# Gated delta-rule attention, then capacity-limited mixture of experts and normalisation

A Trainium2 kernel in raw Bass, and a series of changes to it. Each change is traced through the code, then its result is given.

The kernel runs five phases in sequence: gates, delta-rule attention, mixing with expert routing, the experts, and a weighted combine with a final normalisation. From the attention phase on, each phase describes its work as ops in a `Queue`, and `slot_list` interleaves the ops of several streams into one in-order program per engine. Streams lag each other by whole tiles, so each loop body finishes tiles that an earlier body began, and a last pass emits the ops with negative tile numbers. Each pair of stream and engine has one counting semaphore, preset to two bodies' worth of increments, and each DMA has its own semaphore per slot, which starts at 0. `emit` turns each name in `after` into a wait on such a count, unless an earlier wait of the same body already covers it, and `stores_done` makes the sync engine wait for a phase's last stores.

## The inputs

The reference program's inputs, by name, type and shape:

~~~text
L0_attn_x: float32 [2, 2048, 256]
L0_attn_Wq: float32 [1024, 256]
L0_attn_Wk: float32 [1024, 256]
L0_attn_Wv: float32 [1024, 256]
L0_attn_Wo: float32 [256, 1024]
L0_attn_Wg: float32 [16, 256]
L0_attn_Wb: float32 [16, 256]
L0_attn_cq_w: float32 [1024, 1, 4]
L0_attn_cq_b: float32 [1024]
L0_attn_ck_w: float32 [1024, 1, 4]
L0_attn_ck_b: float32 [1024]
L0_attn_cv_w: float32 [1024, 1, 4]
L0_attn_cv_b: float32 [1024]
L0_ffn_gate_w: float32 [64, 256]
L0_ffn_gate_b: float32 [64]
L0_ffn_w1: float32 [64, 176, 256]
L0_ffn_w2: float32 [64, 256, 176]
L0_ffn_w3: float32 [64, 176, 256]
L0_ffn_ws1: float32 [352, 256]
L0_ffn_ws2: float32 [256, 352]
L0_ffn_ws3: float32 [352, 256]
~~~

## The kernel

This version passes the check below. Parts that the changes do not touch are left out, as marked.

~~~python
from contextlib import ExitStack
import concourse.bass as bass
from concourse import mybir
F32 = mybir.dt.float32
I32 = mybir.dt.int32
U32 = mybir.dt.uint32
ALU = mybir.AluOpType
ACT = mybir.ActivationFunctionType
AX = mybir.AxisListType
NB, T, D = 2, 2048, 256
H, HD = 16, 64
NPAIR = H // 2
NT = T // 128
NTOK = NB * T
NTILE = NB * NT
C = 64
TAPS = 4
E, K, CAP, I = 64, 6, 128, 176
SI = 2 * I
NSLOT = E * CAP
EPS = 1e-5
NEG = -1e30
BIG = 3e38
C_ID, C_INCL, C_SUF, C_MASK, C_STRICT, C_ONES, C_FLAG, C_TOK, C_EBASE, C_END = 0, 128, 256, 384, 448, 576, 704, 720, 721, 785
def view(t, offset, *dims, parts=None):
    row = t[:, :].ap[0][0] if len(t.shape) == 2 else t[tuple([slice(None)] * len(t.shape))].ap[0][0]
    first, count = parts or (0, t.shape[0])
    return bass.AP(t, first * row + offset, [[row, count], *[list(d) for d in dims]])
class Queue:
    BEFORE = 2
    def __init__(self, nc, ctx, tag, tiles, split):
        self.split = split
        self.nc, self.ctx, self.tag, self.U = nc, ctx, tag, tiles
        self.lists, self.names, self.sems, self.per = {}, {}, {}, {}
        self.waits = ctx.enter_context(nc.semaphore(f"{tag}_waits"))
    def sem(self, key):
        if key not in self.sems:
            self.sems[key] = self.ctx.enter_context(self.nc.semaphore(f"{self.tag}_{key}"))
            self.per[key] = 0
        return self.sems[key]
    def before(self, key):
        return self.BEFORE if key[1] == "_" else 0
    def op(self, stream, slot, tile, eng, name, fn, after=(), cost=1.0, dma=False):
        key = f"{name}{tile % self.U}" if dma else f"{stream}_{eng}"
        self.sem(key)
        inc = 16 if dma else 1
        self.per[key] += inc
        self.lists.setdefault((stream, slot), []).append((eng, fn, tile, tuple(after), key, inc, cost))
        if name:
            self.names[(name, tile % self.U)] = (key, self.per[key], tile)
    def slot_list(self, slot, eng, streams):
        items = []
        for s, stream in enumerate(streams):
            ops = self.lists.get((stream, slot), [])
            total, at = sum(x[-1] for x in ops), 0.0
            for n, x in enumerate(ops):
                if x[0] == eng:
                    items.append(((at + x[-1] / 2) / total, s, n, x[1:]))
                at += x[-1]
        return [x[3] for x in sorted(items, key=lambda x: x[:3])]
    def emit(self, eng, handle, streams, c, keep=lambda tile: True):
        waited = {}
        for slot in range(self.U):
            for fn, tile, after, key, inc, _ in self.slot_list(slot, eng, streams):
                if not keep(tile):
                    continue
                guard = False
                for ref in after:
                    name, _, back = ref.partition("-")
                    wanted = tile - int(back or 0)
                    sem_key, count, at = self.names[(name, wanted % self.U)]
                    bodies = (at - wanted) // self.U
                    assert bodies in (0, 1), (ref, tile, at)
                    if any(waited.get((sem_key, b), 0) >= (count if b == bodies else 1) for b in range(bodies + 1)):
                        continue
                    guard = True
                    waited[(sem_key, bodies)] = count
                    value = c.body * self.per[sem_key] + ((self.before(sem_key) - bodies) * self.per[sem_key] + count)
                    handle.wait_ge(self.sems[sem_key], value)
                if guard and eng in self.split:
                    handle.sem_inc(self.waits, 1)
                fn(handle, c).then_inc(self.sems[key], inc)
class Place:
    def __init__(self, pair, group, groups):
        self.pair, self.group = pair, group
        self.body = pair * groups + group
def gates_phase(nc, a, s):
    sem = s.sem
    with ExitStack() as own:
        gz = own.enter_context(nc.sbuf_tensor("gz", [128, NTILE, 32], F32))
        ga = own.enter_context(nc.sbuf_tensor("ga", [128, NTILE * 32], F32))
        ge = own.enter_context(nc.sbuf_tensor("ge", [128, NTILE * 32], F32))
        wgb = own.enter_context(nc.sbuf_tensor("wgb", [128, 2, 32], F32))
        xs = [own.enter_context(nc.sbuf_tensor(f"xs{i}", [128, 2, 512], F32)) for i in range(2)]
        rows = own.enter_context(nc.sbuf_tensor("rows", [128, 4, 128], F32))
        erows = own.enter_context(nc.sbuf_tensor("erows", [128, 4, 128], F32))
        pz = [own.enter_context(nc.psum_tensor(f"pz{i}", [128, 512], F32)) for i in range(2)]
        pg = own.enter_context(nc.psum_tensor("pg", [128, 512], F32))
        ps = own.enter_context(nc.psum_tensor("ps", [128, 512], F32))
        pr = own.enter_context(nc.psum_tensor("pr", [128, 512], F32))
# ... lines 101 to 125 left out
        def _(pe):
            pe.wait_ge(d_c, 16)
            pe.wait_ge(d_w, 16)
            pe.sem_inc(mm, 16)
            with pe.Fori(0, 4) as q:
                for i in range(2):
# ... lines 132 to 146 left out
        def _(ve):
            ve.sem_inc(ev, 2)
            with ve.Fori(0, 4) as q:
                for i in range(2):
# ... lines 151 to 172 left out
        def _(ac):
            ac.wait_ge(dve, 2)
            ac.activation(ge[:, :], ga[:, :], ACT.Exp, scale=-1.0).then_inc(act, 1)
            ac.wait_ge(act, 1)
            ac.activation(ge[:, :], ge[:, :], ACT.Ln, bias=1.0).then_inc(act, 1)
            ac.wait_ge(dve, 6)
            ac.activation(s.kd[:, :, :], s.kd[:, :, :], ACT.Exp).then_inc(act, 1)
            ac.wait_ge(dve, 7)
            ac.activation(view(erows, 0, (1, 512)), view(rows, 0, (1, 512)), ACT.Exp).then_inc(act, 1)
class Memory:
    pass
def softless_rstd(op, name, dst, mv, eps, minus_half, after):
    op("pool", f"{name}_eps", lambda e, c: e.tensor_scalar(dst[:, :], mv[:, 1:2], EPS, None, ALU.add), after, .3)
    op("pool", name, lambda e, c: e.tensor_tensor(dst[:, :], dst[:, :], minus_half[:, :], ALU.pow), (f"{name}_eps",), .3)
def loops(nc, own, Q, streams, outer, inner, finish=None):
    block = own.enter_context(nc.Block())
    def program(eng):
        def _(handle):
            with handle.Fori(0, outer) as i:
                with handle.Fori(0, inner) as j:
                    Q.emit(eng, handle, streams, Place(i, j, inner))
            Q.emit(eng, handle, streams, Place(outer, 0, inner), keep=lambda tile: tile < 0)
            if finish:
                finish(eng, handle)
        return _
    for eng, on in (("pe", block.tensor), ("dve", block.vector), ("act", block.scalar),
                    ("pool", block.gpsimd), ("sp", block.sync)):
        on(program(eng))
def stores_done(Q, bodies, *names):
    def finish(eng, handle):
        if eng == "sp":
            for name in names:
                for k in range(Q.U):
                    key = f"{name}{k}"
                    late = Q.per[key] if Q.names[(name, k)][2] < 0 else 0
                    handle.wait_ge(Q.sems[key], bodies * Q.per[key] + late)
    return finish
def start_queue(nc, Q, fills, more=lambda ve, sem, done: done, loads=()):
    with ExitStack() as own:
        filled = own.enter_context(nc.semaphore(f"{Q.tag}_filled"))
        loaded = own.enter_context(nc.semaphore(f"{Q.tag}_loaded"))
        block = own.enter_context(nc.Block())
        @block.sync
        def _(sp):
            for dst, src in loads:
                sp.dma_start(dst, src).then_inc(loaded, 16)
            if loads:
                sp.wait_ge(loaded, 16 * len(loads))
        @block.vector
        def _(ve):
            for dst, value in fills:
                ve.memset(dst, value).then_inc(filled, 1)
            ve.wait_ge(filled, len(fills))
            ve.wait_ge(filled, more(ve, filled, len(fills)))
            for key, per in Q.per.items():
                if Q.before(key):
                    ve.sem_inc(Q.sems[key], Q.before(key) * per)
U = 4
LAG_B, LAG_C = 1, 2
def half(i):
    return (64 * i, 64)
def delta_phase(nc, a, s):
    with ExitStack() as own:
        def sb(name, cols):
            return own.enter_context(nc.sbuf_tensor(f"delta_{name}", [128, cols], F32))
        def many(name, cols):
            return [sb(f"{name}{i}", cols) for i in range(U)]
        BH = 4 * C
        w = sb("w", 2 * 3 * 128)
        cw = sb("cw", 3 * (TAPS + 1))
        hist = sb("hist", 3 * NB * 131)
        y = sb("y", 3 * NB * 128)
        kv = many("kv", 2 * NB * 128)
        sq = sb("sq", NB * 128)
        norm2 = sb("norm2", 4)
        rnorm = sb("rnorm", 4)
        kh = sb("kh", NB * 128)
        kp = many("kp", NB * 128)
# ... lines 251 to 264 left out
        S = sb("S", NB * C)
        def bank(n, banks=1):
            return own.enter_context(nc.psum_tensor(f"delta_{n}", [128, 512 * banks], F32))
# ... lines 268 to 270 left out
        Q = Queue(nc, own, "dl", U, ("pe", "pool"))
        ident = s.const[:, C_ID:C_ID + 128]
        QKV = ((1, "k"), (2, "v"), (0, "q"))
        def projected(m):
            return p_b[:, 0:256] if m == 0 else p_a[:, 256 * (m - 1):256 * m]
        for k in range(U):
            def op(eng, name, fn, after=(), cost=1.0, k=k, **kw):
                Q.op("A", k, k, eng, name, fn, after, cost, **kw)
            last = (f"-{U}",)
            if k == 0:
                op("sp", "W", lambda e, c: e.dma_start(w[:, :], a["wqkv"][bass.ds(c.pair, 1), :, :].rearrange(
                    "a p n -> (a p) n")), ("proj_q-1",), dma=True)
                op("sp", "CW", lambda e, c: e.dma_start(cw[:, :], a["cw"][bass.ds(c.pair, 1), :, :].rearrange(
                    "a p n -> (a p) n")), ("conv_q0-1", "conv_v0-1"), dma=True)
            op("sp", "R", lambda e, c, k=k: e.dma_start(
# ... lines 286 to 291 left out
                        [[0, 64], [128, 4], [1, C]])), ("exp-2",), dma=True)
            for h in range(2):
                op("sp", f"EG{h}", lambda e, c, k=k, h=h: e.dma_start(
                    view(eg[k], 1, (C + 1, 4), (1, C), parts=half(h)),
                    bass.AP(s.eg_rows, (c.group * U + k) * (NPAIR * 512) + c.pair * 512 + h * 256,
                            [[0, 64], [C, 4], [1, C]])), (f"S1-{U}",), dma=True)
            for m, n in QKV:
                for ch in range(2):
                    op("pe", f"proj_{n}" if ch else None, lambda e, c, m=m, ch=ch, k=k: e.matmul(
                        projected(m), w[:, (ch * 3 + m) * 128:(ch * 3 + m) * 128 + 128],
                        s.xt[:, ch, :, bass.ds((c.group * U + k) * 128, 128)], start=(ch == 0), stop=(ch == 1)),
                        (("W",) if k == 0 else ()) + ("kk0-1", "kqd1-1", "kqd0-1", "kk1-1"), 4)
            op("dve", "carry", lambda e, c, k=k: e.tensor_scalar(
                view(hist, 0, (131, 6), (1, 3)), view(hist, 128, (131, 6), (1, 3)),
                s.const[:, bass.ds(c.group * U + (C_FLAG + k), 1)], None, ALU.mult),
                ("conv_q0-1", "conv_k0-1", "conv_v0-1"), .3)
            filled = {"k": "proj_v", "v": "proj_v", "q": "proj_q"}
            users = {"k": "trk-1", "v": "trv-1", "q": "qcopy-1"}
            for m, n in QKV:
                op("act", f"hist_{n}", lambda e, c, m=m: e.activation(
                    view(hist, m * 262 + 3, (131, NB), (1, 128)),
                    projected(m).rearrange("p (b t) -> p b t", b=NB), ACT.Copy), (filled[n], "carry"))
                op("act", f"conv_{n}3", lambda e, c, m=m: e.activation(
                    y[:, m * 256:m * 256 + 256], projected(m), ACT.Identity,
                    bias=cw[:, m * 5 + 4:m * 5 + 5], scale=cw[:, m * 5 + 3:m * 5 + 4]),
                    (filled[n], users[n]) + (("CW",) if k == 0 else ()))
            for tap in (2, 1, 0):
                for m, n in QKV:
                    ym = view(y, m * 256, (128, NB), (1, 128))
                    op("dve", f"conv_{n}{tap}", lambda e, c, m=m, tap=tap, ym=ym: e.scalar_tensor_tensor(
                        ym, view(hist, m * 262 + tap, (131, NB), (1, 128)),
                        cw[:, m * 5 + tap:m * 5 + tap + 1], ym, ALU.mult, ALU.add),
                        (f"hist_{n}", f"conv_{n}{tap + 1}"))
            for m, n in QKV[:2]:
                for b in range(NB):
                    op("pe", f"tr{n}" if b else None, lambda e, c, m=m, b=b: e.transpose(
                        p_t[:, (m - 1) * 256 + b * 128:(m - 1) * 256 + b * 128 + 128],
                        y[:, m * 256 + b * 128:m * 256 + b * 128 + 128], ident), (f"conv_{n}0", "khT-1"))
            op("act", "kv", lambda e, c, k=k: e.activation(kv[k][:, :], p_t[:, :], ACT.Copy),
               ("trk", "trv", f"r1-{U}"), 2)
            op("pool", "sq", lambda e, c, k=k: e.tensor_tensor(sq[:, :], kv[k][:, 0:256], kv[k][:, 0:256], ALU.mult),
               ("kv", "ss-1"))
            op("dve", "ss", lambda e, c: e.tensor_reduce(
                norm2[:, :], sq[:, :].rearrange("p (g d) -> p g d", d=HD), AX.X, ALU.add), ("sq", "rnorm-1"))
            op("pool", "clip", lambda e, c: e.tensor_scalar(norm2[:, :], norm2[:, :], 1e-24, None, ALU.max), ("ss",), .3)
            op("pool", "rnorm", lambda e, c: e.tensor_tensor(
                rnorm[:, :], norm2[:, :], view(s.minus_half, 0, (0, 4)), ALU.pow), ("clip", "kh-1"))
# ... lines 339 to 345 left out
            for b in range(NB):
                op("pe", "trh" if b else None, lambda e, c, b=b: e.transpose(
                    p_t[:, b * 128:b * 128 + 128], kh[:, b * 128:b * 128 + 128], ident), ("kh", "kv"))
            op("act", "khT", lambda e, c: e.activation(kq[:, 0:256], p_t[:, 0:256], ACT.Copy),
               ("trh", "ga1-1", "kqg-1"))
            op("dve", "qcopy", lambda e, c: e.tensor_copy(kq[:, 256:512], y[:, 0:256]),
# ... lines 352 to 378 left out
        for slot in range(U):
            tile = slot - LAG_B
            k = tile % U
            def op(eng, name, fn, after=(), cost=1.0, slot=slot, tile=tile):
                Q.op("B", slot, tile, eng, name, fn, after, cost)
            def products(name, dst, off, lhs, rhs, after):
                for g in range(4):
                    for ch in range(2):
                        op("pe", name if g + ch == 4 else None, lambda e, c, g=g, ch=ch: e.matmul(
                            view(dst, off + g * C, (1, C), parts=half(ch)), lhs(g, ch), rhs(g, ch),
                            start=True, stop=True), after)
# ... lines 390 to 394 left out
            products("M1", p_n, BH, lambda g, ch, k=k: view(kk[k], g * C, (1, C), parts=half(ch)),
                     lambda g, ch: view(s.const, C_ID + 64 * ch, (1, C), parts=half(ch)), ("kk0", "kk1", "m32-1"))
            op("act", "m1", lambda e, c: e.activation(mk[:, :], p_n[:, BH:2 * BH], ACT.Copy), ("M1", "X32-1"))
            op("dve", "n1", lambda e, c, n_all=n_all, kk_all=kk_all: e.tensor_copy(n_all, kk_all),
               ("kk0", "kk1", "X32-1"))
            op("dve", "x1", lambda e, c, x_all=x_all, kk_all=kk_all: e.tensor_tensor(
                x_all, view(eye, 0, (0, 4), (1, C)), kk_all, ALU.subtract), ("tt-1",))
            for p in (2, 4, 8, 16, 32):
# ... lines 403 to 406 left out
                if p < 32:
                    op("dve", f"n{p}", lambda e, c, n_all=n_all: e.tensor_copy(
                        n_all, view(p_n, 0, (C, 4), (1, C))), (f"N{p}", f"M{p}"))
                op("act", f"m{p}", lambda e, c: e.activation(mk[:, :], p_n[:, BH:2 * BH], ACT.Copy),
                   (f"M{p}",) + ((f"X{q}", f"n{p}") if 2 < p < 32 else (f"X{q}",) if p == 32 else ("n2",)))
                products(f"X{p}", p_x, 0, transposed, product, (f"m{p}", f"x{q}"))
# ... lines 413 to 416 left out
        for slot in range(U):
            tile = slot - LAG_C
            k = tile % U
            def op(eng, name, fn, after=(), cost=1.0, slot=slot, tile=tile, **kw):
                Q.op("C", slot, tile, eng, name, fn, after, cost, **kw)
# ... lines 422 to 424 left out
            for ch in range(2):
# ... lines 426 to 448 left out
                op("act", f"U{ch}", lambda e, c, ch=ch: e.activation(
                    view(u, 0, (1, BH), parts=half(ch)), view(p_ks, 128, (1, BH), parts=half(ch)), ACT.Copy),
                    (f"u{ch}", f"oU{ch}-1"))
                for b in range(NB):
# ... lines 453 to 463 left out
                for b in range(NB):
                    for h in range(2):
                        op("pe", f"oU{ch}" if b + h == 2 else None, lambda e, c, b=b, h=h, ch=ch, k=k: e.matmul(
# ... lines 467 to 469 left out
                            start=False, stop=(ch == 1 and b == 1), skip_group_check=True), ("kqd0", "kqd1"))
            op("act", "out", lambda e, c, k=k: e.activation(o[k % 2][:, :], p_o[:, 0:256], ACT.Copy, scale=HD ** -0.5),
               ("oU1", "OUT-2"))
            op("sp", "OUT", lambda e, c, slot=slot, k=k: e.dma_start(
                bass.AP(s.ot, (c.body * U + slot) * 128 * 256, [[256, 128], [1, 256]]), o[k % 2][:, :]),
                ("out",), dma=True)
        def more(ve, sem, done):
            for t in eg:
                ve.memset(view(t, 0, (C + 1, 4), (1, 1)), 1.0).then_inc(sem, 1)
            for i in range(2):
                ve.tensor_copy(eye[64 * i:64 * i + 64, :], s.const[64 * i:64 * i + 64, 64 * i:64 * i + 64]).then_inc(sem, 1)
            return done + U + 2
# ... lines 482 to 484 left out
def mix_phase(nc, a, s):
    with ExitStack() as own:
        def sb(name, cols, dt=F32):
            return own.enter_context(nc.sbuf_tensor(f"mix_{name}", [128, cols], dt))
        def two(name, cols, dt=F32):
            return [sb(f"{name}{i}", cols, dt) for i in range(2)]
# ... lines 491 to 503 left out
        def bank(n):
            return own.enter_context(nc.psum_tensor(f"mix_{n}", [128, 512], F32))
        p_y = [bank("p_y0"), bank("p_y1")]
        p_tt, p_g, p_h1, p_h3, p_z = bank("p_tt"), bank("p_g"), bank("p_h1"), bank("p_h3"), bank("p_z")
        Q = Queue(nc, own, "mx", 2, ("dve", "pool"))
        ident = s.const[:, C_ID:C_ID + 128]
        for k in range(2):
            def op(eng, name, fn, after=(), cost=1.0, k=k, **kw):
                Q.op("P", k, k, eng, name, fn, after, cost, **kw)
# ... lines 513 to 533 left out
            for ch in range(2):
                op("pe", "x1tr" if ch else None, lambda e, c, ch=ch, k=k: e.transpose(
                    p_tt[:, ch * 128:ch * 128 + 128], x1[k][:, ch * 128:ch * 128 + 128], ident), ("x1", "x1t-1"))
            op("act", "x1t", lambda e, c, k=k: e.activation(x1t[k][:, :], p_tt[:, 0:D], ACT.Copy),
               ("x1tr", "up3-2", "logits-2"))
        for slot_ in range(2):
            tile = slot_ - 1
            k = tile % 2
            def op(eng, name, fn, after=(), cost=1.0, slot_=slot_, tile=tile, **kw):
                Q.op("R", slot_, tile, eng, name, fn, after, cost, **kw)
# ... lines 544 to 562 left out
            if tile == 0:
                op("dve", "cnt_start", lambda e, c: e.tensor_scalar(
                    cnt[:, :], cnt[:, :], s.const[:, bass.ds(c.body + C_FLAG, 1)], None, ALU.mult), ("cnt-1",))
            op("dve", "pos", lambda e, c: e.tensor_tensor(pos[:, :], p_g[:, 64:128], cnt[:, :], ALU.add),
               ("counts", "cnt_start" if tile == 0 else "cnt-1"))
            op("dve", "cnt", lambda e, c: e.tensor_tensor(cnt[:, :], p_g[:, 128:192], cnt[:, :], ALU.add), ("pos",))
            op("dve", "keep", lambda e, c: e.scalar_tensor_tensor(
                keep[:, :], pos[:, :], float(CAP), mask[:, :], ALU.is_lt, ALU.mult), ("cnt",))
            op("dve", "back", lambda e, c: e.tensor_tensor(pos[:, :], s.ebase[:, :], pos[:, :], ALU.subtract), ("keep",))
            op("dve", "val", lambda e, c: e.tensor_tensor(val[:, :], pos[:, :], keep[:, :], ALU.mult), ("back",))
            op("dve", "wk", lambda e, c: e.tensor_tensor(wk[:, :], score[:, :], keep[:, :], ALU.mult), ("val",))
            op("dve", "v8", lambda e, c: e.max(v8[:, :], val[:, :]), ("wk",))
            op("dve", "slot", lambda e, c, k=k: e.tensor_scalar(
                slot[k][:, :], v8[:, :], -1.0, float(NSLOT), ALU.mult, ALU.add), ("v8", f"SC{K - 1}-2", "SC0-2"))
            op("dve", "slot_g", lambda e, c, k=k, d=tile: e.tensor_scalar(
                view(s.gslot, (c.body * 2 + (d + 2)) * 8, (1, 8)), slot[k][:, :], float(NSLOT - 1), float(CAP), ALU.min, ALU.add), ("slot",))
            for i in range(K):
                op("dve", f"w{i}", lambda e, c, i=i: e.scalar_tensor_tensor(
                    junk[:, :], val[:, :], v8[:, i:i + 1], wk[:, :], ALU.is_equal, ALU.mult,
                    accum_out=w6[:, i:i + 1]), ("slot_g",) + ((f"w{i - 1}",) if i else ()))
            op("dve", "w6", lambda e, c, d=tile: e.tensor_copy(
                view(s.gweight, (c.body * 2 + (d + 2)) * 8, (1, K)), w6[:, 0:K]), (f"w{K - 1}",))
            op("dve", "tok", lambda e, c, k=k: e.tensor_copy(tok[k][:, :], tokf[:, :]), (f"SC{K - 1}-2",))
            op("dve", "tokf", lambda e, c: e.tensor_scalar(tokf[:, :], tokf[:, :], 128.0, None, ALU.add), ("tok",))
            for i in range(K):
                op("pool", f"SC{i}", lambda e, c, i=i, k=k: e.indirect_dma_start(
                    out=s.tok.ap(), out_offset=bass.IndirectOffsetOnAxis(ap=slot[k][:, i:i + 1], axis=0),
                    in_=tok[k][:, :], in_offset=None, bounds_check=NSLOT - 1, oob_is_err=False),
                    ("slot", "tok"), dma=True)
            for name, wt, dst in (("up1", ws1, p_h1), ("up3", ws3, p_h3)):
                for piece in range(3):
                    for ch in range(2):
                        op("pe", name if piece * 2 + ch == 5 else None,
                           lambda e, c, wt=wt, dst=dst, piece=piece, ch=ch, k=k: e.matmul(
                               dst[:, piece * 128:piece * 128 + 128],
                               wt[:, ch * SP3 + piece * 128:ch * SP3 + piece * 128 + 128],
                               x1t[k][:, ch * 128:ch * 128 + 128], start=(ch == 0), stop=(ch == 1)),
                           ("x1t", "h-1"))
# ... lines 601 to 609 left out
            op("dve", "xz", lambda e, c, k=k, d=tile: e.tensor_tensor(
                view(s.xz, (c.body * 2 + (d + 2)) * D, (1, D)), p_z[:, 0:D], x1[k][:, :], ALU.add), ("down", "x1"))
        def more(ve, sem, done):
            ve.tensor_scalar(tokf[:, :], s.const[:, C_TOK:C_TOK + 1], -128.0, None, ALU.add).then_inc(sem, 1)
            return done + 1
        start_queue(nc, Q, [(t[:, :], 0.0) for t in (*x1t, *x1, wk, val)] + [(cnt[:, :], 1e6), (m6[:, :], -BIG / 2), (biased[:, :], -BIG / 2)],
                    more, [(wo[:, :], a["wo"]), (gw[:, :], a["gw"]), (ws1[:, :], a["ws1"]), (ws3[:, :], a["ws3"]),
                           (ws2[:, :], a["ws2"]),
                           (gb[:, :], bass.AP(a["gb"].tensor, 0, [[0, 128], [1, E]])),
                           (s.tok.ap().rearrange("(p n) o -> p (n o)", p=128), a["zeros"])])
        bodies = NTILE // 2
        loops(nc, own, Q, ("P", "R"), NB, NT // 2, stores_done(Q, bodies, "X1", *[f"SC{i}" for i in range(K)]))
def expert_phase(nc, a, s):
    with ExitStack() as own:
        def sb(name, cols, dt=F32):
            return own.enter_context(nc.sbuf_tensor(f"expert_{name}", [128, cols], dt))
        def two(name, cols, dt=F32):
            return [sb(f"{name}{i}", cols, dt) for i in range(2)]
        REST = I - 128
        tokens, by_expert, as_float = sb("tokens", E, I32), sb("by_expert", CAP, I32), sb("as_float", CAP)
        idx, xb, xbt = two("idx", 1, I32), two("xb", D), two("xbt", D)
        w13, w2a, w2b = two("w13", 2 * SI), two("w2a", D), two("w2b", D)
        gate, he, het, yb = two("eg", I), two("he", I), two("het", 256), two("yb", D)
        def bank(n):
            return own.enter_context(nc.psum_tensor(f"expert_{n}", [128, 512], F32))
        p_xt, p_h, p_ht, p_yb = bank("p_xt"), [bank("p_eh0"), bank("p_eh1")], bank("p_ht"), bank("p_yb")
        Q = Queue(nc, own, "ex", 2, ("pool",))
        ident = s.const[:, C_ID:C_ID + 128]
        for k in range(2):
            def op(eng, name, fn, after=(), cost=1.0, k=k, **kw):
                Q.op("X", k, k, eng, name, fn, after, cost, **kw)
            op("sp", "W13", lambda e, c, k=k: e.dma_start(
                w13[k][:, :], a["w13"][bass.ds(c.body * 2 + k, 1), :, :].rearrange("a p n -> (a p) n")),
               ("eh-2",), dma=True)
            op("sp", "W2A", lambda e, c, k=k: e.dma_start(
                w2a[k][:, :], a["w2"][bass.ds(c.body * 2 + k, 1), 0:128, :].rearrange("a p n -> (a p) n")),
               ("edown-2",), dma=True)
            op("sp", "W2B", lambda e, c, k=k: e.dma_start(
                w2b[k][0:REST, :], a["w2"][bass.ds(c.body * 2 + k, 1), 128:I, :].rearrange("a p n -> (a p) n")),
               ("edown-2",), dma=True)
            op("dve", "idx", lambda e, c, k=k: e.tensor_copy(idx[k][:, :], tokens[:, bass.ds(c.body * 2 + k, 1)]), ("XB-2",))
            op("pool", "XB", lambda e, c, k=k: e.indirect_dma_start(
                out=xb[k][:, :], out_offset=None, in_=s.x1.ap(),
                in_offset=bass.IndirectOffsetOnAxis(ap=idx[k][:, 0:1], axis=0)), ("idx", "xbtr-2"), dma=True)
            for ch in range(2):
                op("pe", "xbtr" if ch else None, lambda e, c, ch=ch, k=k: e.transpose(
                    p_xt[:, ch * 128:ch * 128 + 128], xb[k][:, ch * 128:ch * 128 + 128], ident), ("XB", "xbt-1"))
            op("act", "xbt", lambda e, c, k=k: e.activation(xbt[k][:, :], p_xt[:, 0:D], ACT.Copy), ("xbtr", "eh-2"))
            for ch in range(2):
                op("pe", "eh" if ch else None, lambda e, c, ch=ch, k=k: e.matmul(
                    p_h[k][:, 0:SI], xbt[k][:, ch * 128:ch * 128 + 128], w13[k][:, ch * SI:ch * SI + SI],
                    start=(ch == 0), stop=(ch == 1)), ("xbt", "W13", "ehid-2"), 5)
        for slot in range(2):
            tile = slot - 1
            k = tile % 2
            def op(eng, name, fn, after=(), cost=1.0, slot=slot, tile=tile, **kw):
                Q.op("Y", slot, tile, eng, name, fn, after, cost, **kw)
# ... lines 667 to 673 left out
            op("pe", "htr", lambda e, c, k=k: e.transpose(p_ht[0:REST, 128:256], he[k][:, 128:I], ident), ("ehid",))
            op("act", None, lambda e, c, k=k: e.activation(het[k][:, 0:128], p_ht[:, 0:128], ACT.Copy), ("htr", "edown-2"))
            op("act", "het", lambda e, c, k=k: e.activation(
                het[k][0:REST, 128:256], p_ht[0:REST, 128:256], ACT.Copy), ("htr",))
            op("pe", None, lambda e, c, k=k: e.matmul(
                p_yb[:, 0:D], het[k][:, 0:128], w2a[k][:, :], start=True, stop=False), ("het", "W2A", "W2B", "yb-1"), 2)
            op("pe", "edown", lambda e, c, k=k: e.matmul(
                p_yb[:, 0:D], het[k][0:REST, 128:256], w2b[k][0:REST, :], start=False, stop=True), (), 2)
            op("dve", "yb", lambda e, c, k=k: e.tensor_copy(yb[k][:, :], p_yb[:, 0:D]), ("edown", "YB-2"))
            op("sp", "YB", lambda e, c, k=k, slot=slot: e.dma_start(
                bass.AP(s.yb, (c.body * 2 + slot) * CAP * D, [[D, 128], [1, D]]), yb[k][:, :]), ("yb",), dma=True)
        start_queue(nc, Q, [(t[:, :], 0.0) for t in (*gate, *he, *het, *w2a, *w2b, *p_h)],
                    loads=[(by_expert[0:E, :], bass.AP(s.tok, 0, [[CAP, E], [1, CAP]]))])
        turned = own.enter_context(nc.semaphore("ex_turned"))
        with nc.Block() as block:
            @block.vector
            def _(ve):
                ve.tensor_copy(as_float[0:E, :], by_expert[0:E, :]).then_inc(turned, 1)
                ve.wait_ge(turned, 2)
                ve.tensor_copy(tokens[:, :], p_ht[:, 0:E]).then_inc(turned, 1)
            @block.tensor
            def _(pe):
                pe.wait_ge(turned, 1)
                pe.transpose(p_ht[:, 0:E], as_float[0:E, :], s.const[0:E, C_ID:C_ID + E]).then_inc(turned, 1)
        loops(nc, own, Q, ("Y", "X"), 1, E // 2, stores_done(Q, E // 2, "YB"))
def combine_phase(nc, a, s, out):
    with ExitStack() as own:
        def sb(name, cols, dt=F32):
            return own.enter_context(nc.sbuf_tensor(f"combine_{name}", [128, cols], dt))
        def two(name, cols, dt=F32):
            return [sb(f"{name}{i}", cols, dt) for i in range(2)]
        idx, wt, g, acc, res = two("cidx", 8, I32), two("cw8", 8), two("g", K * D), two("acc", D), two("res", D)
        st, mv, rstd = sb("cst", 6), sb("cmv", 2), sb("crstd", 1)
        Q = Queue(nc, own, "co", 2, ("dve", "pool"))
        for k in range(2):
            def op(eng, name, fn, after=(), cost=1.0, k=k, **kw):
                Q.op("G", k, k, eng, name, fn, after, cost, **kw)
            op("dve", "idx", lambda e, c, k=k: e.tensor_copy(
                idx[k][:, :], view(s.gslot, (c.body * 2 + (k + 2)) * 8, (1, 8))), tuple(f"G{i}-2" for i in range(K)))
            op("dve", "wt", lambda e, c, k=k: e.tensor_copy(
                wt[k][:, 0:K], view(s.gweight, (c.body * 2 + (k + 2)) * 8, (1, K))), (f"acc{K - 1}-2",))
            for i in range(K):
                op("pool", f"G{i}", lambda e, c, i=i, k=k: e.indirect_dma_start(
                    out=g[k][:, i * D:i * D + D], out_offset=None, in_=s.yb.ap(),
                    in_offset=bass.IndirectOffsetOnAxis(ap=idx[k][:, i:i + 1], axis=0)), ("idx", f"acc{i}-2"), dma=True)
        for slot in range(2):
            tile = slot - 1
            k = tile % 2
            def op(eng, name, fn, after=(), cost=1.0, slot=slot, tile=tile, **kw):
                Q.op("S", slot, tile, eng, name, fn, after, cost, **kw)
            for i in range(K):
                op("dve", f"acc{i}", lambda e, c, i=i, k=k, d=tile: e.scalar_tensor_tensor(
                    acc[k][:, :], g[k][:, i * D:i * D + D], wt[k][:, i:i + 1],
                    acc[k][:, :] if i else view(s.xz, (c.body * 2 + (d + 2)) * D, (1, D)), ALU.mult, ALU.add),
                    (f"G{i}", f"acc{i - 1}" if i else "wt"))
            op("dve", "st", lambda e, c, k=k: e.bn_stats(st[:, :], acc[k][:, :]), (f"acc{K - 1}",))
            op("dve", "mv", lambda e, c: e.bn_aggr(mv[:, :], st[:, :]), ("st", "rstd-1"))
            softless_rstd(op, "rstd", rstd, mv, EPS, s.minus_half, ("mv", "res-1"))
            op("dve", "res", lambda e, c, k=k: e.tensor_scalar(
                res[k][:, :], acc[k][:, :], mv[:, 0:1], rstd[:, 0:1], ALU.subtract, ALU.mult), ("rstd", "RES-2"))
            op("sp", "RES", lambda e, c, k=k, d=tile: e.dma_start(
                bass.AP(out, (c.body * 2 + (d + 1)) * 128 * D, [[D, 128], [1, D]]), res[k][:, :]), ("res",), dma=True)
        start_queue(nc, Q, [(t[:, :], 0.0) for t in (*g, *wt)])
        loops(nc, own, Q, ("S", "G"), 1, NTILE // 2, stores_done(Q, NTILE // 2, "RES"))
def program(nc, a, out):
    with ExitStack() as ctx:
        s = Memory()
        def sb(name, shape, dt=F32):
            return ctx.enter_context(nc.sbuf_tensor(name, shape, dt))
        s.sem = lambda name: ctx.enter_context(nc.semaphore(name))
        s.const = sb("const", [128, C_END])
        s.minus_half = sb("minus_half", [128, 1])
        s.ebase = s.const[:, C_EBASE:C_EBASE + E]
        s.gi_rows = nc.dram_tensor("gi_rows", [NTILE * H, 128], F32, kind="Internal")
        s.eg_rows = nc.dram_tensor("eg_rows", [NTILE * H, 128], F32, kind="Internal")
        s.ot = nc.dram_tensor("ot", [NPAIR * NT + U, 128, NB * 128], F32, kind="Internal")
        s.x1 = nc.dram_tensor("x1", [NTOK, D], F32, kind="Internal")
        s.tok = nc.dram_tensor("slot_tokens", [NSLOT, 1], I32, kind="Internal")
        s.yb = nc.dram_tensor("slot_rows", [NSLOT + CAP, D], F32, kind="Internal")
        with ExitStack() as attention:
            s.xt = attention.enter_context(nc.sbuf_tensor("xt", [128, 2, NB, T], F32))
            s.cs = attention.enter_context(nc.sbuf_tensor("cs", [128, NTILE, H], F32))
            s.kd = attention.enter_context(nc.sbuf_tensor("kd", [128, NTILE, H], F32))
            gates_phase(nc, a, s)
            delta_phase(nc, a, s)
        s.gslot = sb("gslot", [128, (NTILE + 2) * 8], I32)
        s.gweight = sb("gweight", [128, (NTILE + 2) * 8])
        s.xz = sb("xz", [128, (NTILE + 2) * D])
        mix_phase(nc, a, s)
        expert_phase(nc, a, s)
        combine_phase(nc, a, s, out)
def constants():
    import numpy as np
    c = np.zeros((128, C_END), np.float32)
    i, j = np.indices((128, 128))
    same = i // C == j // C
    c[:, C_ID:C_ID + 128] = i == j
    c[:, C_INCL:C_INCL + 128] = same & (i <= j)
    c[:, C_SUF:C_SUF + 128] = same & (i > j)
    c[:, C_MASK:C_MASK + C] = np.where(i[:, :C] % C <= j[:, :C], 0, NEG)
# ... lines 774 to 776 left out
    c[:, C_TOK] = np.arange(128)
    c[:, C_EBASE:C_EBASE + E] = NSLOT - CAP * np.arange(E)
    return c
def kernel(**inputs):
# ... lines 781 to 785 left out
    def in_chunks(m):
        return f(m.T.reshape(2, 128, -1).transpose(1, 0, 2).reshape(128, -1))
    def padded(m, rows):
        return np.concatenate([m, np.zeros((rows - m.shape[0], m.shape[1]), m.dtype)])
# ... lines 790 to 793 left out
    arrays = {
# ... lines 795 to 808 left out
        "w2": f(g["ffn_w2"].transpose(0, 2, 1)),
        "zeros": np.zeros((128, NSLOT // 128), np.int32),
    }
    nc = bacc.Bacc("TRN2", target_bir_lowering=False, num_devices=1)
    a = {n: nc.dram_tensor(f"in_{n}", v.shape, mybir.dt.from_np(v.dtype), kind="ExternalInput").ap()
         for n, v in arrays.items()}
    out = nc.dram_tensor("out", (128 + NTOK, D), F32, kind="ExternalOutput")
# ... lines 816 to 819 left out
~~~

## The check

Each version is built for the chip and then run in the instruction-level simulator with its race detector on. The run must end, and the outputs must be finite and agree with the reference within bounds. A version can fail by a data race (a PSUM bank conflict among them), a semaphore race, a deadlock, NaN or inf, wrong values, a read of memory that it has not written, or a refusal by the build. The simulator fills memory that was never written with NaN and refuses most reads of bytes that still belong to an earlier tile.

## Change 1, to the kernel above

This one passes the check and is taken as given; later changes start from it.

~~~diff
--- before.py
+++ after.py
@@ -749,7 +749,7 @@
         s.ot = nc.dram_tensor("ot", [NPAIR * NT + U, 128, NB * 128], F32, kind="Internal")
         s.x1 = nc.dram_tensor("x1", [NTOK, D], F32, kind="Internal")
         s.tok = nc.dram_tensor("slot_tokens", [NSLOT, 1], I32, kind="Internal")
-        s.yb = nc.dram_tensor("slot_rows", [NSLOT + CAP, D], F32, kind="Internal")
+        s.yb = nc.dram_tensor("slot_rows", [NSLOT + CAP * 2, D], F32, kind="Internal")
         with ExitStack() as attention:
             s.xt = attention.enter_context(nc.sbuf_tensor("xt", [128, 2, NB, T], F32))
             s.cs = attention.enter_context(nc.sbuf_tensor("cs", [128, NTILE, H], F32))
~~~

## Change 2, on top of change 1

~~~diff
--- before.py
+++ after.py
@@ -225,8 +225,7 @@
             ve.wait_ge(filled, len(fills))
             ve.wait_ge(filled, more(ve, filled, len(fills)))
             for key, per in Q.per.items():
-                if Q.before(key):
-                    ve.sem_inc(Q.sems[key], Q.before(key) * per)
+                ve.sem_inc(Q.sems[key], Q.BEFORE * per)
 U = 4
 LAG_B, LAG_C = 1, 2
 def half(i):
~~~

The change makes `start_queue` add `Q.BEFORE * per` to every semaphore of the queue, where it did so only for keys with a nonzero `Q.before(key)`. Two things are to be checked: whether the semaphores of the engine streams start at the count that `emit` assumes, and whether a wait on a DMA's semaphore, in `emit` or `stores_done`, is met only once that DMA has landed.

`before` returns 2 for keys such as `A_pe`, whose second character is an underscore. For those, `start_queue` added `2 * per` already in the version it starts from, and `emit` asks for `c.body * per + (2 - bodies) * per + count`. Start and wait agree, so the engine streams are sound.

`W` is issued at `k == 0` under key `W0`, with `per` 16, and `before` gives 0 for it. The new line nevertheless puts 32 on `W0`. In body 0 the first `proj_k` matmul asks for 0 * 16 + 0 + 16 = 16, which the 32 meets before the load has added anything. Its other names point one body back, where the preset meets them. The load has landed only when the count reaches 48, so PE reads `w` while SDMA engines may still be writing it. No other line orders the two: a data race on `w`.

`stores_done` has the same fault, 32 short per key, but it stands behind the loops, so the read of `w` comes first.

Verdict: it fails with a data race.

Result: the version failed with a data race.

~~~text
RaceCondition: Single-core race (core 0)
READ(delta_w) without proper synchronization with prior op WRITE(delta_w) that updates dl_W0 to 48, but this READ only waited on dl_W0 >= 0. The prior op is SDMA packets on HWDGE queue of SP (qSPDynamicHW) engines 0,1,2,3,4,5,6,7,8,9,10,11,12,13,14,15 (#19 on engine 0).
Prior Instruction I-3311 :  SP DMACopy out=[dt.float32@delta_w_set:[[768, 128], [1, 768]], R64[SP_bcreg0_lo:SP_bcreg0_hi]] in=[dt.float32@in_wqkv_set:R[SP_tmp_3309][[768, 128], [1, 768]], R64[SP_bcreg0_lo:SP_bcreg0_hi]] queue=qSPDynamicHW mode=Copy oob_is_err=True cce_op=AluOpType.bypass single_packet=False ant_dge_precooked=True  update:S[dl_W0]+=16
[cut]
~~~

## Change 3, on top of change 1

~~~diff
--- before.py
+++ after.py
@@ -75,7 +75,7 @@
                         continue
                     guard = True
                     waited[(sem_key, bodies)] = count
-                    value = c.body * self.per[sem_key] + ((self.before(sem_key) - bodies) * self.per[sem_key] + count)
+                    value = (c.body + (self.BEFORE - bodies)) * self.per[sem_key] + count
                     handle.wait_ge(self.sems[sem_key], value)
                 if guard and eng in self.split:
                     handle.sem_inc(self.waits, 1)
~~~

The change computes the wait value in `emit` with `self.BEFORE` for every key, in place of `self.before(sem_key)`. Two things are to be checked: whether each wait on a DMA's semaphore asks for a count that `start_queue` and the DMAs issued by then bring it to, and whether each wait on an engine stream's semaphore is met only after the named op has completed.

`start_queue` skips keys for which `before` is 0, so `W0` starts at 0, and SP adds 16 to it once a body, at `k == 0`. In body 0 the first projection matmul now asks for (0 + 2 - 0) * 16 + 16 = 48. That takes three loads, so PE stands there until the `W` of bodies 1 and 2 has landed.

SP works through its list in order. Before it leaves body 0 it must pass `OUT` of stream C's slot 0, which waits for `out` on ACT, and `out` waits for `oU1` on PE. `slot_list` sorts by share of each stream's cost: the projections stand at the head of A behind its loads, while `oU1` is the last PE op of C. PE thus has `oU1` behind the blocked matmul. PE waits for SP, SP for ACT, ACT for PE, with `W0` left at 16: a deadlock.

Engine stream keys already had `before` equal to 2. Their wait values are the same numbers, matched by the preset `2 * per`, so those waits still follow the named op.

Verdict: it deadlocks.

Result: the version deadlocked.

~~~text
DeadlockException: Deadlock detected!
simulate(): machine quiescent with 5 timeline(s) still parked — deadlock:
  Core 0: ACT waits for PE, PE waits for SP, SP waits for ACT.
  The program has branches, so an instruction said to be still to come may never run.
  Core 0: ACT is stuck at I-5512 (FusedRegOps, just before kernel.py:410): dl_B_pe (Sem134) is 970 and must be >= 984. PE I-330 (Matmult, kernel.py:387) adds 1 on each pass of its loop, and PE is stuck in that loop at I-376; 599 more instructions would add to it.
  Core 0: PE is stuck at I-376 (RegisterAlu, just before kernel.py:300): dl_W0 (Sem112) is 16 and must be >= 48. SP I-3341 (DMACopy, kernel.py:281) adds 16 on each pass of its loop, and SP is stuck in that loop at I-5542.
[cut]
~~~

## Change 4, on top of change 1

~~~diff
--- before.py
+++ after.py
@@ -310,11 +310,11 @@
             for m, n in QKV:
                 op("act", f"hist_{n}", lambda e, c, m=m: e.activation(
                     view(hist, m * 262 + 3, (131, NB), (1, 128)),
-                    projected(m).rearrange("p (b t) -> p b t", b=NB), ACT.Copy), (filled[n], "carry"))
+                    projected(m).rearrange("p (b t) -> p b t", b=NB), ACT.Copy), (f"proj_{n}", "carry"))
                 op("act", f"conv_{n}3", lambda e, c, m=m: e.activation(
                     y[:, m * 256:m * 256 + 256], projected(m), ACT.Identity,
                     bias=cw[:, m * 5 + 4:m * 5 + 5], scale=cw[:, m * 5 + 3:m * 5 + 4]),
-                    (filled[n], users[n]) + (("CW",) if k == 0 else ()))
+                    (f"proj_{n}", users[n]) + (("CW",) if k == 0 else ()))
             for tap in (2, 1, 0):
                 for m, n in QKV:
                     ym = view(y, m * 256, (128, NB), (1, 128))
~~~

The change makes `hist_{n}` and `conv_{n}3` wait for their own projection, `proj_{n}`, in place of the one that `filled` named. Two things are to be checked: whether the reads of `projected(m)` for `k` stay apart from the PE writes for `v` in `p_a`, and whether the next tile's projection matmuls start only after the `hist_{n}` and `conv_{n}3` reads have finished.

`projected(1)` is `p_a[:, 0:256]` and `projected(2)` is `p_a[:, 256:512]`. `filled` already named `proj_v` for v and `proj_q` for q, so only k's wait moves. `proj_k` names k's `ch == 1` matmul; the Trainium skill's page "PSUM — Partial Sum Buffer" says matmuls complete in program order, so that count covers both halves of k's sum. The same page calls a simultaneous PE write and ScalarE read of one bank and quadrant a collision on the chip, and the check counts a PSUM bank conflict as a data race; here ACT's reads of k come after v's writes, so neither a data race nor a wrong value arises.

On DVE, stream A runs the taps as k2, v2, q2, k1, v1, q1, k0, v0, q0. Each `conv_{n}2` waits for `hist_{n}` and `conv_{n}3`, and the queue is FIFO, so `conv_v0` follows all six ACT reads. The `trv` transposes wait for `conv_v0` and precede the next slot's projections on PE. Those matmuls therefore start after the reads.

Verdict: it passes the check.

Result: the version passed the check.
